# A change to a kernel

A Trainium2 kernel in raw Bass. Each change is traced through the code before it is run; then its result is given, and at the end why.

## The inputs

The reference program's inputs, by name, type and shape:

~~~text
x: float32 [32, 64, 512]
ctx_4096: float32 [32, 64, 512]
mask_1x1xSxS2_ff0: float32 [1, 1, 64, 64]
g_xattn: float32 [1]
g_ffn: float32 [1]
L0_xattn_Wq: float32 [4096, 512]
L0_xattn_Wk: float32 [1024, 512]
L0_xattn_Wv: float32 [1024, 512]
L0_xattn_Wo: float32 [512, 4096]
L0_xattn_q_norm_w: float32 [128]
L0_xattn_k_norm_w: float32 [128]
L0_ffn_gate_w: float32 [16, 512]
L0_ffn_w_gate_up: float32 [16, 256, 512]
L0_ffn_w_down: float32 [16, 512, 128]
L0_ffn_shared_w_gate_up: float32 [1024, 512]
L0_ffn_shared_w_down: float32 [512, 512]
~~~

## The kernel

This version passes the check below. Parts that the changes do not touch are left out, as marked.

~~~python
from contextlib import ExitStack
import numpy as np
import concourse.bass as bass
from concourse import mybir
F32 = mybir.dt.float32
F32R = mybir.dt.float32r
BF16 = mybir.dt.bfloat16
I32 = mybir.dt.int32
U32 = mybir.dt.uint32
ALU = mybir.AluOpType
ACT = mybir.ActivationFunctionType
AX = mybir.AxisListType.X
P = 128
B, S, D = 32, 64, 512
T = B * S
KD = D // P
H, KVH, HD = 32, 8, 128
HG = H // KVH
NT = T // P
CT = 2 * P
NC = T // CT
CB = CT // S
STEPS = KVH * NC
E, EI = 16, 128
SI = 512
NB = (2 * T + E * (P - 1)) // P
PAIRS = (NB - 3) // 2
YT = 8
EPS = 1e-5
LN2_GROUPS = ((0, 8), (8, 14), (14, 16))
KV_PIECES = ((0, 1024), (1024, 2048), (2048, 4096), (4096, 6144), (6144, 8192))
def build(nc, x, ctxT, wk, wv, w_att, w_shd, mask, g_x, g_f, q_w, k_w, gate, w_gu, w_dn, out):
    kbuf = nc.dram_tensor("kbuf", [STEPS, P, CT], F32, kind="Internal").ap()
    vbuf = nc.dram_tensor("vbuf", [STEPS, P, CT], F32, kind="Internal").ap()
    h2buf = nc.dram_tensor("h2buf", [T, D], F32, kind="Internal").ap()
    ybuf = nc.dram_tensor("ybuf", [NB * P, D], F32, kind="Internal").ap()
    k_st = kbuf.rearrange("(g c) p (b t) -> c b p g t", g=KVH, b=2)
    v_st = vbuf.rearrange("(g c) p (b t) -> c b p g t", g=KVH, b=2)
    h2_t = h2buf.rearrange("(n p) d -> n p d", p=P)
    y_t = ybuf.rearrange("(n p) d -> n p d", p=P)
    with ExitStack() as ctx:
        def sb(name, shape, dt=F32, stack=ctx):
            return stack.enter_context(nc.sbuf_tensor(name, shape, dt))
        def sem(name):
            return ctx.enter_context(nc.semaphore(name))
# ... lines 46 to 63 left out
            hT = sb("hT", [P, NC, 2, KD, CT], F32R, a)
# ... lines 65 to 67 left out
        with ExitStack() as a:
            W = [[sb(f"w{p}{'hl'[q]}", [P, 4096], F32R, a) for q in range(2)] for p in range(2)]
# ... lines 70 to 98 left out
            ve1 = sb("ve1", [P, 1], F32, a)
            rs1 = sb("rs1", [P, 1], F32, a)
        with ExitStack() as a:
            qs = sb("qs", [P, 2, CB, 2, S], F32, a)
            sq = sb("sq", [P, 2, CB, 2, S], F32, a)
            pb = sb("pb", [P, 8, S], F32, a)
            sst = sb("sst", [P, 8, 32], F32, a)
            sb("below_draw", [P, 1280], F32, a)
            pt = [sb(f"pt{'hl'[q]}", [P, 2, HG * S], F32R, a) for q in range(2)]
            ah = sb("ah", [P, 2, HG, 2, S], F32R, a)
            al = sb("al", [P, 2, HG, 2, S], F32R, a)
            kt = sb("kt", [P, CB, S], F32, a)
            vt = sb("vt", [P, 2, HD], F32, a)
            wraw = sb("wraw", [P, 512], F32, a)
            vhl = [sb(f"vt{'hl'[q]}", [P, 2, HD], F32R, a) for q in range(2)]
            ones32 = sb("ones32", [P, 32], F32, a)
# ... lines 115 to 165 left out
        xt3 = (sgt[0], aft[0])
        xg = (*xg01, aft[0], sgt[0])
        PS = [ctx.enter_context(nc.psum_tensor(f"ps{q}", [P, 512], F32)) for q in range(8)]
# ... lines 169 to 179 left out
        w0_in, w_hi, w_lo, acc_zero = sem("w0_in"), sem("w_hi"), sem("w_lo"), sem("acc_zero")
        wr_in, kt_in, vt_in = sem("wr_in"), sem("kt_in"), sem("vt_in")
        q_done, q_copy, q_sq, ss_done, q_var, q_rt = (
            sem("q_done"), sem("q_copy"), sem("q_sq"), sem("ss_done"), sem("q_var"), sem("q_rt"))
        s_done, s_scaled, s_masked, s_max, s_sub, s_exp, s_sum, s_rcp, p_ready = (
            sem("s_done"), sem("s_scaled"), sem("s_masked"), sem("s_max"), sem("s_sub"), sem("s_exp"),
            sem("s_sum"), sem("s_rcp"), sem("p_ready"))
        ss_turned, v_split, pT_hi = sem("ss_turned"), sem("v_split"), sem("pT_hi")
        pT_done, pT_evac, pv_done, a_hi, a_lo, o_done, acc_done = (
            sem("pT_done"), sem("pT_evac"), sem("pv_done"), sem("a_hi"), sem("a_lo"), sem("o_done"),
            sem("acc_done"))
        x3_in, x1_done, st_done, mv_done, var3, rt3, nb_ok, h2_done, h2_act, h2_stored, h2T_done, h2T_hi, h2T_lo = (
            [sem("x3_in0"), sem("x3_in1")], sem("x1_done"), sem("st_done"), sem("mv_done"), sem("var3"), sem("rt3"),
            sem("nb_ok"), sem("h2_done"), sem("h2_act"), [sem(f"h2_stored{q}") for q in range(4)], sem("h2T_done"), sem("h2T_hi"), sem("h2T_lo"))
# ... lines 194 to 213 left out
        def _(sp):
# ... lines 215 to 247 left out
            sp.wait_ge(v_stored, 16 * NT + 16)
            sp.wait_ge(k_stored, 16 * NT + 16)
            sp.wait_ge(hT_lo, NT)
            sp.dma_start(kt[:].rearrange("p b t -> p (b t)"), kbuf[0]).then_inc(kt_in, 16)
            sp.dma_start(vt[:].rearrange("p b t -> p (b t)"), vbuf[0]).then_inc(vt_in, 16)
            sp.dma_start(graw[:], gate).then_inc(g_in, 16)
            def next_loads(i, x_tiles=None):
                sp.wait_ge(s_done, i + 1)
                sp.dma_start(kt[:].rearrange("p b t -> p (b t)"), kbuf[i + 1]).then_inc(kt_in, 16)
                sp.wait_ge(v_split, 2 * i + 2)
                sp.dma_start(vt[:].rearrange("p b t -> p (b t)"), vbuf[i + 1]).then_inc(vt_in, 16)
                if x_tiles is not None:
                    x_tiles()
                sp.wait_ge(w_hi, i + 8)
                sp.wait_ge(w_lo, i + 8)
                sp.dma_start(wraw[:], w_att[i + NC]).then_inc(wr_in, 16)
            with sp.Fori(0, STEPS - NC) as i:
                next_loads(i)
            next_loads(STEPS - NC)
            sp.dma_start(xt3[0][:], x[0]).then_inc(x3_in[0], 16)
            sp.dma_start(xt3[1][:], x[1]).then_inc(x3_in[1], 16)
            next_loads(STEPS - NC + 1)
            with sp.Fori(0, NC - 3) as t:
                def x_tiles():
                    for q in range(2):
                        sp.wait_ge(x1_done, 2 * t + 1 + q)
                        sp.dma_start(xt3[q][:], x[2 * t + 2 + q]).then_inc(x3_in[q], 16)
                next_loads(t + STEPS - NC + 2, x_tiles)
            sp.wait_ge(w_hi, STEPS + 7)
            sp.wait_ge(w_lo, STEPS + 7)
            sp.dma_start(wraw[:], w_att[STEPS - 1 + NC]).then_inc(wr_in, 16)
            for n in range(2 * (NC - 2), NT):
                sp.wait_ge(x1_done, n - 1)
                sp.dma_start(xt3[n % 2][:], x[n]).then_inc(x3_in[n % 2], 16)
            for q in range(4):
                sp.wait_ge(h2_done, q + 1)
# ... lines 284 to 293 left out
            def load_gate_up(c, done=wgu_in):
                sp.wait_ge(gu_done, 8 * c + 8)
                sp.dma_start(wgu[:, bass.ds(4 * c, 4), :],
                             w_gu[bass.ds(4 * c, 4)].rearrange("e p n -> p e n")).then_inc(done, 16)
# ... lines 298 to 305 left out
            def store_block(b, q):
                sp.wait_ge(ye_ok, b + 3)
                sp.dma_start(y_t[b], ye[q][:]).then_inc(y_st[q], 16)
# ... lines 309 to 323 left out
        def _(pool):
# ... lines 325 to 353 left out
            def inverse_root(j):
                pool.wait_ge(q_var, j + 1)
                pool.tensor_tensor(qr[:], qv[:], mhalf[:, 0:8], ALU.pow).then_inc(q_rt, 1)
# ... lines 357 to 398 left out
            for n in range(NT):
                if n >= YT:
                    pool.wait_ge(add2, n - YT + 1)
                for s in range(2):
                    pool.indirect_dma_start(y[s][n % YT][:], None, ybuf,
                                            bass.IndirectOffsetOnAxis(sli[:, s, n:n + 1], 0)).then_inc(y_in[s][n % YT], 16)
        def group_of(n):
            return 1 + sum(n >= n1 for n0, n1 in LN2_GROUPS)
        def h2_ready(n):
            if n < 4:
                return h2_done, n + 1
            return (h2_done, 5 + (n - 5) // 2) if n % 2 else (h2_act, 1 + (n - 4) // 2)
        def pv_view(bp, b2):
            return PS[4 + b2][:, bp * 256:(bp + 1) * 256].rearrange("p (h s) -> p h s", s=S)
        def split_product(pe, dst, l_hi, l_lo, r_hi, r_lo, first, last):
            pe.matmul(dst, l_hi, r_lo, start=first, stop=False)
            pe.matmul(dst, l_lo, r_hi, start=False, stop=False)
            return pe.matmul(dst, l_hi, r_hi, start=False, stop=last)
        @block.tensor
        def _(pe):
# ... lines 419 to 454 left out
                            for q in range(4):
                                mm = pe.transpose(PS[4 + j][:, q * P:(q + 1) * P], kn[:, 4 * j + q, :], ident[:])
                            mm.then_inc(kT_done, 1)
            def q_head(hp, h, chunk, w):
                for k in range(KD):
                    c0 = k * 512 + (2 * hp + h) * P
                    hc = [hT[:, bass.ds(chunk, 1), x_, k, :].rearrange("p a t -> p (a t)") for x_ in range(2)]
                    mm = split_product(pe, PS[hp][:, h * CT:(h + 1) * CT], w[0][:, c0:c0 + P],
                                       w[1][:, c0:c0 + P], hc[0], hc[1], k == 0, k == KD - 1)
                return mm
            def scores(j):
                pe.wait_ge(q_copy, 2 * j + 2)
                pe.wait_ge(kt_in, 16 * j + 16)
                for hp in range(2):
                    for b in range(CB):
                        for h in range(2):
                            mm = pe.matmul(PS[3][h * S:(h + 1) * S, (CB * hp + b) * S:(CB * hp + b + 1) * S],
                                           qs[:, hp, b, h], kt[:, b, :], start=True, stop=True)
                mm.then_inc(s_done, 1)
            def q_sums(j):
                pe.wait_ge(q_sq, 2 * j + 2)
                squares = sq[:].rearrange("p a b h s -> p (a b) (h s)")
                for r in range(4):
                    rows = slice(32 * r, 32 * r + 32)
                    mm = pe.matmul(PS[2][rows, 0:256], ones32[:], squares[:, :, rows], start=True, stop=True)
                mm.then_inc(ss_done, 1)
            def project_out(bp, w_o, heads):
                for h in heads:
                    c0 = 2048 + h * 512
                    lh, ll = (t[:, bp, h].rearrange("p b s -> p (b s)") for t in (ah, al))
                    mm = split_product(pe, PS[6 + bp][:], lh, ll, w_o[0][:, c0:c0 + 512],
                                       w_o[1][:, c0:c0 + 512], h == 0, h == HG - 1)
                if heads[-1] == HG - 1:
                    mm.then_inc(o_done, 1)
            def transpose_probs(i):
                for m in range(4):
                    if m % 2 == 0:
                        pe.wait_ge(p_ready, 2 * i + 1 + m // 2)
                    src = pb[:, CB * (m // 2) + 2 * (m % 2):CB * (m // 2) + 2 * (m % 2) + 2, :]
                    mm = pe.transpose(PS[2 + m % 2][:, m // 2 * P:(m // 2 + 1) * P], src.rearrange("p b s -> p (b s)"), ident[:])
                mm.then_inc(pT_done, 1)
            def probs_v(i):
                pe.wait_ge(v_split, 2 * i + 2)
                pe.wait_ge(a_hi, 4 * i + 4)
                pe.wait_ge(a_lo, 4 * i + 4)
                for bp in range(2):
                    pe.wait_ge(pT_hi, 2 * i + 1 + bp)
                    pe.wait_ge(pT_evac, 2 * i + 1 + bp)
                    for z, (v_part, p_part) in enumerate(((0, 1), (1, 0), (0, 0))):
                        for b2 in range(2):
                            rows = slice(b2 * S, (b2 + 1) * S)
                            mm = pe.matmul(PS[4 + b2][:, bp * 256:(bp + 1) * 256], vhl[v_part][rows, bp, :],
                                           pt[p_part][rows, bp, :], start=(z == 0), stop=(z == 2))
                            if bp == 1 and z == 2:
                                mm.then_inc(pv_done, 1)
            def step(i, chunk_q, w_q, w_o, w_before, q_ready, o_ready):
                if q_ready is not None:
                    pe.wait_ge(w_lo, q_ready)
                pe.wait_ge(q_sq, 2 * i + 1)
                q_head(0, 0, chunk_q, w_q)
                q_head(0, 1, chunk_q, w_q).then_inc(q_done, 1)
                pe.wait_ge(q_sq, 2 * i + 2)
                q_head(1, 0, chunk_q, w_q)
                transpose_probs(i)
                q_head(1, 1, chunk_q, w_q).then_inc(q_done, 1)
                probs_v(i)
                scores(i + 1)
                q_sums(i + 1)
                pe.wait_ge(acc_done, 2 * i + 1)
                project_out(1, w_before, (0, 1, 2, 3))
                pe.wait_ge(w_lo, o_ready)
                pe.wait_ge(a_hi, 4 * i + 6)
                pe.wait_ge(a_lo, 4 * i + 6)
                pe.wait_ge(acc_done, 2 * i + 2)
                project_out(0, w_o, (0, 1, 2, 3))
            pe.wait_ge(w_lo, 4)
            for hp in range(2):
                q_head(hp, 0, 0, W[0])
                q_head(hp, 1, 0, W[0]).then_inc(q_done, 1)
            scores(0)
            pe.wait_ge(acc_zero, 4)
            q_sums(0)
            def group(i0, p, last=False):
                step(i0, 1, W[p], W[p], W[1 - p], None, i0 + 8)
                with pe.Fori(0, NC - 2) as t:
                    step(i0 + 1 + t, t + 2, W[p], W[p], W[p], None, i0 + 8)
                if not last:
                    step(i0 + NC - 1, 0, W[1 - p], W[p], W[p], i0 + 12, i0 + 8)
            with pe.Fori(0, KVH // 2 - 1) as gg:
                for p in range(2):
                    group(2 * NC * gg + NC * p, p)
            group(STEPS - 2 * NC, 0)
            group(STEPS - NC, 1, last=True)
            pe.wait_ge(acc_done, 2 * STEPS - 1)
            pe.wait_ge(a_hi, 4 * STEPS)
            pe.wait_ge(a_lo, 4 * STEPS)
            project_out(1, W[1], (0, 1, 2, 3))
            transpose_probs(STEPS - 1)
            probs_v(STEPS - 1)
            pe.wait_ge(a_hi, 4 * STEPS + 2)
            pe.wait_ge(a_lo, 4 * STEPS + 2)
            pe.wait_ge(acc_done, 2 * STEPS)
            project_out(0, W[1], (0, 1, 2, 3))
            pe.wait_ge(a_hi, 4 * STEPS + 4)
            pe.wait_ge(a_lo, 4 * STEPS + 4)
            pe.wait_ge(acc_done, 2 * STEPS + 1)
            project_out(1, W[1], (0, 1, 2, 3))
            pe.wait_ge(g_lo_ok, 1)
# ... lines 563 to 594 left out
            def down(c, it, tl):
                c0, ts = it * 512, slice(tl * P, (tl + 1) * P)
                return split_product(pe, PS[4 * (c % 2) + tl][:], act_hl[:, c, it, 0, ts], act_hl[:, c, it, 1, ts],
                                     dn_hi[:, c0:c0 + 512], dn_lo[:, c0:c0 + 512], it == 0, it == 3)
# ... lines 599 to 648 left out
            def expert_T(b, j):
                pe.wait_ge(xg_in[j], 4 * (b - j) + 16)
                for k in range(KD):
                    mm = pe.transpose(PS[j % 2][:, k * P:(k + 1) * P], xg[j][:, k * P:(k + 1) * P], ident[:])
                mm.then_inc(xgT_done, 1)
# ... lines 654 to 720 left out
        def _(act):
# ... lines 722 to 732 left out
            def split_first(slices):
                for z in slices:
                    act.copy(W[0][0][:, z * 512:(z + 1) * 512], accf[:, z * 512:(z + 1) * 512]).then_inc(w_hi, 1)
# ... lines 736 to 765 left out
            act.wait_ge(v_stored, 16 * NT + 16)
            act.wait_ge(k_stored, 16 * NT + 16)
            act.wait_ge(hT_lo, NT)
            q_view = lambda hp: PS[hp][:].rearrange("p (h b s) -> p b h s", h=2, b=CB)
            def q_out(hp, j):
                act.wait_ge(q_done, 2 * j + 1 + hp)
                act.copy(qs[:, hp], q_view(hp)).then_inc(q_copy, 1)
            def squares(hp, j):
                act.wait_ge(ss_done, j + 1)
                act.activation(sq[:, hp], q_view(hp), ACT.Square).then_inc(q_sq, 1)
            def exps(j):
                for hp in range(2):
                    act.wait_ge(s_sub, 2 * j + 1 + hp)
                    act.activation(pb[:, CB * hp:CB * hp + CB, :], pb[:, CB * hp:CB * hp + CB, :], ACT.Exp).then_inc(
                        s_exp, 1)
            for hp in range(2):
                q_out(hp, 0)
                squares(hp, 0)
            split_first(range(4, 8))
            exps(0)
            def probs_hi(i):
                act.wait_ge(pT_done, i + 1)
                for bp in range(2):
                    act.copy(pt[0][:, bp, :], PS[2 + bp][:, 0:HG * S]).then_inc(pT_hi, 1)
            def a_hi_tile(i, bp):
                if bp == 1:
                    act.wait_ge(o_done, 2 * i + 1)
                    act.wait_ge(a_lo, 4 * i + 6)
                for b2 in range(2):
                    act.wait_ge(pv_done, 2 * i + 3 + b2)
                    act.copy(ah[:, bp, :, b2, :], pv_view(bp, b2)).then_inc(a_hi, 1)
            def split_slice(i, w, sl):
                act.wait_ge(wr_in, 16 * i + 16)
                act.copy(w[0][:, bass.ds(sl * 512, 512)] if not isinstance(sl, int) else
                         w[0][:, sl * 512:(sl + 1) * 512], wraw[:]).then_inc(w_hi, 1)
            def act_step(i, w, sl):
                act.wait_ge(s_done, i + 1)
                q_out(0, i + 1)
                squares(0, i + 1)
                probs_hi(i)
                q_out(1, i + 1)
                squares(1, i + 1)
                a_hi_tile(i, 0)
                a_hi_tile(i, 1)
                split_slice(i, w, sl)
                exps(i + 1)
            with act.Fori(0, KVH // 2 - 1) as gg:
                for p in range(2):
                    i0 = 2 * NC * gg + NC * p
                    with act.Fori(0, NC) as t:
                        act_step(i0 + t, W[1 - p], t)
            act.wait_ge(g_in, 16)
            act.wait_ge(const_dve, 2)
            act.copy(g_hl[:, :, 0:E], graw[:].rearrange("p (k e) -> p k e", k=KD)).then_inc(g_hi_ok, 1)
            for p in range(2):
                i0 = STEPS - 2 * NC + NC * p
                with act.Fori(0, NC - p) as t:
                    act_step(i0 + t, W[1 - p], t)
            probs_hi(STEPS - 1)
            a_hi_tile(STEPS - 1, 0)
            a_hi_tile(STEPS - 1, 1)
            split_slice(STEPS - 1, W[0], NC - 1)
            for n in range(NT):
                act.wait_ge(h2T_done, n + 1)
                act.copy(hT[:, n // 2, 0, :, (n % 2) * P:(n % 2 + 1) * P],
# ... lines 831 to 837 left out
            for c in range(4):
                act.wait_ge(lg_done, c + 1)
                act.copy(lgT[:, c * 512:(c + 1) * 512], PS[4 + c][0:E, :]).then_inc(lg_evac, 1)
                act.copy(lgT2[:, c * 512:(c + 1) * 512], PS[4 + c][2 * E:3 * E, :]).then_inc(lg_evac, 1)
            def xT_out(b, q):
                act.wait_ge(xgT_done, b + 1)
                act.copy(xgT[q][:].rearrange("p k t -> p (k t)"), PS[q][:]).then_inc(xgT_evac, 1)
            def silu_shared(c, first=False):
                for it in range(4):
# ... lines 847 to 859 left out
            def silu(b, q):
                act.wait_ge(eg_done, b + 1)
                act.activation(sge[:], PS[2 + q][:, 0:EI], ACT.Silu).then_inc(e_sil, 1)
# ... lines 863 to 880 left out
        def _(dve):
# ... lines 882 to 940 left out
            def add_out(count, bp, tile):
                dve.wait_ge(o_done, count)
                dst = accf[:, bass.ds(tile * D, D)] if not isinstance(tile, int) else \
                    accf[:, tile * D:(tile + 1) * D]
                dve.tensor_tensor(dst, PS[6 + bp][:], dst, ALU.add).then_inc(acc_done, 1)
            def a_rest(i, bp):
                for b2 in range(2):
                    dve.wait_ge(a_hi, 4 * i + 5 + 2 * bp + b2)
                    dve.tensor_tensor(al[:, bp, :, b2, :], pv_view(bp, b2), ah[:, bp, :, b2, :],
                                      ALU.subtract).then_inc(a_lo, 1)
            def softmax(j, *meanwhile):
                per_row = lambda t: t[:].unsqueeze(2).to_broadcast([P, 8, S])
                dve.wait_ge(ss_done, j + 2)
                dve.transpose(sst[:].rearrange("p b r -> p (b r)"), PS[2][:, 0:256]).then_inc(ss_turned, 1)
                dve.wait_ge(ss_turned, j + 1)
                dve.tensor_scalar(qv[:], sst[:, :, 0], HD * EPS, None, ALU.add).then_inc(q_var, 1)
                half = lambda t, hp: t[:, CB * hp:CB * hp + CB, :]
                half_row = lambda t, hp: t[:, CB * hp:CB * hp + CB].unsqueeze(2).to_broadcast([P, CB, S])
                if meanwhile:
                    meanwhile[0]()
                dve.wait_ge(q_rt, j + 1)
                dve.wait_ge(s_done, j + 1)
                dve.tensor_tensor(pb[:], PS[3][:].rearrange("p (b s) -> p b s", s=S), per_row(qr),
                                  ALU.mult).then_inc(s_scaled, 1)
                dve.wait_ge(s_scaled, j + 1)
                dve.tensor_tensor(pb[:], pb[:], maskb[:].unsqueeze(1).to_broadcast([P, 8, S]),
                                  ALU.add).then_inc(s_masked, 1)
                dve.wait_ge(s_masked, j + 1)
                dve.tensor_reduce(mx[:], pb[:], AX, ALU.max).then_inc(s_max, 1)
                dve.wait_ge(s_max, j + 1)
                for hp in range(2):
                    dve.tensor_tensor(half(pb, hp), half(pb, hp), half_row(mx, hp), ALU.subtract).then_inc(s_sub, 1)
                if meanwhile:
                    meanwhile[1]()
                dve.wait_ge(s_exp, 2 * j + 2)
                dve.tensor_reduce(sm[:], pb[:], AX, ALU.add).then_inc(s_sum, 1)
                dve.wait_ge(s_sum, j + 1)
                dve.reciprocal(rc[:], sm[:]).then_inc(s_rcp, 1)
                dve.wait_ge(s_rcp, j + 1)
                for hp in range(2):
                    dve.tensor_tensor(half(pb, hp), half(pb, hp), half_row(rc, hp), ALU.mult).then_inc(p_ready, 1)
            def probs_lo(i):
                for bp in range(2):
                    dve.wait_ge(pT_hi, 2 * i + 1 + bp)
                    dve.tensor_tensor(pt[1][:, bp, :], PS[2 + bp][:, 0:HG * S], pt[0][:, bp, :],
                                      ALU.subtract).then_inc(pT_evac, 1)
            def slice_lo(i, w, sl):
                dve.wait_ge(w_hi, i + 9)
                ws = bass.ds(sl * 512, 512) if not isinstance(sl, int) else slice(sl * 512, (sl + 1) * 512)
                dve.tensor_tensor(w[1][:, ws], wraw[:], w[0][:, ws], ALU.subtract).then_inc(w_lo, 1)
            def residual(n, b):
                row = acc[:, n, :] if isinstance(n, int) else acc[:, bass.ds(n, 1), :].rearrange("p a d -> p (a d)")
                st = st3[:, n, :] if isinstance(n, int) else st3[:, bass.ds(n, 1), :].rearrange("p a d -> p (a d)")
                dve.wait_ge(x3_in[b], 8 * (n - b) + 16)
                dve.scalar_tensor_tensor(out=row, in0=row, scalar=tg[:, 0:1], in1=xt3[b][:],
                                         op0=ALU.mult, op1=ALU.add).then_inc(x1_done, 1)
                dve.wait_ge(x1_done, n + 1)
                dve.bn_stats(st, row).then_inc(st_done, 1)
            def dve_step(i, w, sl, tile, tile_before, complete=(None, None)):
                probs_lo(i)
                if complete[0] is not None:
                    residual(complete[0], 1)
                a_rest(i, 0)
                if complete[1] is not None:
                    residual(complete[1], 0)
                def while_root():
                    add_out(2 * i + 1, 1, tile_before)
                    a_rest(i, 1)
                softmax(i + 1, while_root, lambda: add_out(2 * i + 2, 0, tile))
                slice_lo(i, w, sl)
            dve.wait_ge(v_stored, 16 * NT + 16)
            dve.wait_ge(k_stored, 16 * NT + 16)
            softmax(0, lambda: rest_first(range(4, 8)), lambda: None)
            dve.wait_ge(pool_const, 7)
            dve.tensor_copy(trib[:], tri[:]).then_inc(tri_ok, 1)
            dve.memset(g_hl[:].rearrange("p k e -> p (k e)").bitcast(F32), 0.0).then_inc(const_dve, 1)
            dve.wait_ge(acc_zero, 5)
            def group(i0, p):
                dve_step(i0, W[1 - p], 0, 0, NT - 1)
                with dve.Fori(0, NC - 2) as t:
                    dve_step(i0 + 1 + t, W[1 - p], t + 1, 2 * t + 2, 2 * t + 1)
                dve_step(i0 + NC - 1, W[1 - p], NC - 1, NT - 2, NT - 3)
            with dve.Fori(0, KVH // 2 - 1) as gg:
                for p in range(2):
                    group(2 * NC * gg + NC * p, p)
            dve.wait_ge(g_hi_ok, 1)
            dve.wait_ge(const_dve, 2)
            dve.tensor_tensor(g_hl[:, :, 2 * E:3 * E], graw[:].rearrange("p (k e) -> p k e", k=KD), g_hl[:, :, 0:E],
                              ALU.subtract).then_inc(g_lo_ok, 1)
            group(STEPS - 2 * NC, 0)
            i0 = STEPS - NC
            dve_step(i0, W[0], 0, 0, NT - 1)
            dve.wait_ge(const_act, 1)
            dve_step(i0 + 1, W[0], 1, 2, 1, (None, 0))
            with dve.Fori(0, NC - 3) as t:
                dve_step(i0 + 2 + t, W[0], t + 2, 2 * t + 4, 2 * t + 3, (2 * t + 1, 2 * t + 2))
            def statistics(z):
                n0, n1 = LN2_GROUPS[z]
                for n in range(n0, n1):
                    dve.wait_ge(st_done, n + 1)
                    dve.bn_aggr(mv3[:, n, :], st3[:, n, :]).then_inc(mv_done, 1)
                dve.wait_ge(mv_done, n1)
                dve.tensor_scalar(ve3[:, n0:n1], mv3[:, n0:n1, 1], EPS, None, ALU.add).then_inc(var3, 1)
            def normalise(n):
                dve.wait_ge(rt3, group_of(n))
                if n >= 4:
                    dve.wait_ge(h2_stored[n % 4], 16 * (n // 4) + 16)
                dve.tensor_scalar(h2[n % 4][:], acc[:, n, :], mv3[:, n, 0:1], rs3[:, n:n + 1], ALU.subtract,
                                  ALU.mult).then_inc(h2_done, 1)
            def shift(z):
                ts = slice(*LN2_GROUPS[z])
                dve.wait_ge(rt3, z + 1)
                dve.scalar_tensor_tensor(out=nb3[:, ts], in0=mv3[:, ts, 0], scalar=-1.0, in1=rs3[:, ts],
                                         op0=ALU.mult, op1=ALU.mult).then_inc(nb_ok, 1)
            def h2T_rest(n):
                dve.wait_ge(h2T_hi, n + 1)
                part = [hT[:, n // 2, x_, :, (n % 2) * P:(n % 2 + 1) * P] for x_ in range(2)]
                dve.tensor_tensor(part[1], PS[n % 4][:].rearrange("p (k t) -> p k t", k=KD), part[0],
                                  ALU.subtract).then_inc(h2T_lo, 1)
            i = STEPS - 1
            add_out(2 * i + 1, 1, 13)
            probs_lo(i)
            statistics(0)
            a_rest(i, 0)
            a_rest(i, 1)
            residual(11, 1)
            residual(12, 0)
            for n in range(4):
                normalise(n)
            shift(0)
            dve.wait_ge(acc_done, 2 * i + 3)
            residual(13, 1)
            statistics(1)
            slice_lo(i, W[0], NC - 1)
            add_out(2 * i + 2, 0, 14)
            dve.wait_ge(acc_done, 2 * i + 4)
            residual(14, 0)
            add_out(2 * i + 3, 1, 15)
            shift(1)
            for n in range(4):
                h2T_rest(n)
                if n % 2:
                    normalise(n + 4)
            dve.wait_ge(acc_done, 2 * i + 5)
            residual(15, 1)
            statistics(2)
# ... lines 1087 to 1100 left out
            def link(ins):
                links[0] += 1
                ins.then_inc(rt_dve, 1)
                dve.wait_ge(rt_dve, links[0])
# ... lines 1105 to 1184 left out
            def gated(b, q):
                dve.wait_ge(e_sil, b + 1)
                dve.tensor_tensor(acte[:], PS[2 + q][:, EI:2 * EI], sge[:], ALU.mult).then_inc(e_act, 1)
# ... lines 1188 to 1245 left out
def kernel(**inputs):
# ... lines 1247 to 1250 left out
    pt = np.ascontiguousarray
    def by_k(w):
        return w.reshape(w.shape[0], KD, P).transpose(2, 1, 0)
    def halves(w):
        return pt(by_k(w).reshape(P, KD, 2, 512).transpose(0, 2, 1, 3).reshape(P, 4096))
# ... lines 1256 to 1277 left out
    aps = {k: nc.dram_tensor(f"in_{k}", v.shape, mybir.dt.from_np(v.dtype), kind="ExternalInput").ap()
           for k, v in arrays.items()}
    out = nc.dram_tensor("out_0", (NT, P, D), F32, kind="ExternalOutput").ap()
# ... lines 1281 to 1284 left out
~~~

## The check

Each version is built for the chip and then run in the instruction-level simulator with its race detector on. The run must end, and the outputs must be finite and agree with the reference within bounds. A version can fail by a data race, a semaphore race, a deadlock, NaN or inf, wrong values, a read of memory that it has not written, or a refusal by the build. The simulator fills memory that was never written with NaN and refuses most reads of bytes that still belong to an earlier tile.

## Change 1, to the kernel above

~~~diff
--- before.py
+++ after.py
@@ -34,6 +34,7 @@
     vbuf = nc.dram_tensor("vbuf", [STEPS, P, CT], F32, kind="Internal").ap()
     h2buf = nc.dram_tensor("h2buf", [T, D], F32, kind="Internal").ap()
     ybuf = nc.dram_tensor("ybuf", [NB * P, D], F32, kind="Internal").ap()
+    k_pair = kbuf.rearrange("(d c) p n -> d p c n", c=2)
     k_st = kbuf.rearrange("(g c) p (b t) -> c b p g t", g=KVH, b=2)
     v_st = vbuf.rearrange("(g c) p (b t) -> c b p g t", g=KVH, b=2)
     h2_t = h2buf.rearrange("(n p) d -> n p d", p=P)
@@ -99,15 +100,14 @@
             ve1 = sb("ve1", [P, 1], F32, a)
             rs1 = sb("rs1", [P, 1], F32, a)
         with ExitStack() as a:
-            qs = sb("qs", [P, 2, CB, 2, S], F32, a)
-            sq = sb("sq", [P, 2, CB, 2, S], F32, a)
+            qs = sb("qs", [P, 2, 2 * CB, S], F32, a)
+            sq = sb("sq", [P, 2, 2 * CB, S], F32, a)
             pb = sb("pb", [P, 8, S], F32, a)
             sst = sb("sst", [P, 8, 32], F32, a)
-            sb("below_draw", [P, 1280], F32, a)
-            pt = [sb(f"pt{'hl'[q]}", [P, 2, HG * S], F32R, a) for q in range(2)]
+            pt = [sb(f"pt{'hl'[q]}", [P, 4, HG * S], F32R, a) for q in range(2)]
             ah = sb("ah", [P, 2, HG, 2, S], F32R, a)
             al = sb("al", [P, 2, HG, 2, S], F32R, a)
-            kt = sb("kt", [P, CB, S], F32, a)
+            kt = sb("kt", [P, 2 * CB, S], F32, a)
             vt = sb("vt", [P, 2, HD], F32, a)
             wraw = sb("wraw", [P, 512], F32, a)
             vhl = [sb(f"vt{'hl'[q]}", [P, 2, HD], F32R, a) for q in range(2)]
@@ -248,35 +248,35 @@
             sp.wait_ge(v_stored, 16 * NT + 16)
             sp.wait_ge(k_stored, 16 * NT + 16)
             sp.wait_ge(hT_lo, NT)
-            sp.dma_start(kt[:].rearrange("p b t -> p (b t)"), kbuf[0]).then_inc(kt_in, 16)
+            def load_k(d):
+                sp.dma_start(kt[:].rearrange("p (c b) t -> p c (b t)", c=2),
+                             k_pair[d]).then_inc(kt_in, 16)
+            load_k(0)
             sp.dma_start(vt[:].rearrange("p b t -> p (b t)"), vbuf[0]).then_inc(vt_in, 16)
             sp.dma_start(graw[:], gate).then_inc(g_in, 16)
-            def next_loads(i, x_tiles=None):
-                sp.wait_ge(s_done, i + 1)
-                sp.dma_start(kt[:].rearrange("p b t -> p (b t)"), kbuf[i + 1]).then_inc(kt_in, 16)
-                sp.wait_ge(v_split, 2 * i + 2)
-                sp.dma_start(vt[:].rearrange("p b t -> p (b t)"), vbuf[i + 1]).then_inc(vt_in, 16)
-                if x_tiles is not None:
-                    x_tiles()
+            def next_loads(d, odd, x_tiles=()):
+                i = 2 * d + odd
                 sp.wait_ge(w_hi, i + 8)
                 sp.wait_ge(w_lo, i + 8)
                 sp.dma_start(wraw[:], w_att[i + NC]).then_inc(wr_in, 16)
-            with sp.Fori(0, STEPS - NC) as i:
-                next_loads(i)
-            next_loads(STEPS - NC)
-            sp.dma_start(xt3[0][:], x[0]).then_inc(x3_in[0], 16)
-            sp.dma_start(xt3[1][:], x[1]).then_inc(x3_in[1], 16)
-            next_loads(STEPS - NC + 1)
-            with sp.Fori(0, NC - 3) as t:
-                def x_tiles():
-                    for q in range(2):
-                        sp.wait_ge(x1_done, 2 * t + 1 + q)
-                        sp.dma_start(xt3[q][:], x[2 * t + 2 + q]).then_inc(x3_in[q], 16)
-                next_loads(t + STEPS - NC + 2, x_tiles)
+                if odd:
+                    sp.wait_ge(s_done, i + 1)
+                    load_k(d + 1)
+                for n in x_tiles:
+                    if n >= 2:
+                        sp.wait_ge(x1_done, n - 1)
+                    sp.dma_start(xt3[n % 2][:], x[n]).then_inc(x3_in[n % 2], 16)
+                sp.wait_ge(v_split, 2 * i + 2)
+                sp.dma_start(vt[:].rearrange("p b t -> p (b t)"), vbuf[i + 1]).then_inc(vt_in, 16)
+            with sp.Fori(0, (STEPS - NC) // 2) as d:
+                for odd in range(2):
+                    next_loads(d, odd)
+            for t in range(NC - 1):
+                next_loads((STEPS - NC) // 2 + t // 2, t % 2, {0: (), 1: (0, 1), 2: ()}.get(t, (2 * t - 4, 2 * t - 3)))
             sp.wait_ge(w_hi, STEPS + 7)
             sp.wait_ge(w_lo, STEPS + 7)
             sp.dma_start(wraw[:], w_att[STEPS - 1 + NC]).then_inc(wr_in, 16)
-            for n in range(2 * (NC - 2), NT):
+            for n in range(2 * (NC - 3), NT):
                 sp.wait_ge(x1_done, n - 1)
                 sp.dma_start(xt3[n % 2][:], x[n]).then_inc(x3_in[n % 2], 16)
             for q in range(4):
@@ -410,6 +410,10 @@
             return (h2_done, 5 + (n - 5) // 2) if n % 2 else (h2_act, 1 + (n - 4) // 2)
         def pv_view(bp, b2):
             return PS[4 + b2][:, bp * 256:(bp + 1) * 256].rearrange("p (h s) -> p h s", s=S)
+        def pT_view(q):
+            return PS[2 + q][:, 0:2 * P].rearrange("p (m n) -> p m n", m=2)
+        def pt_view(x_, q, hp):
+            return pt[x_][:].rearrange("p (m q) n -> p m q n", q=2)[:, :, q, hp * P:(hp + 1) * P]
         def split_product(pe, dst, l_hi, l_lo, r_hi, r_lo, first, last):
             pe.matmul(dst, l_hi, r_lo, start=first, stop=False)
             pe.matmul(dst, l_lo, r_hi, start=False, stop=False)
@@ -455,28 +459,28 @@
                             for q in range(4):
                                 mm = pe.transpose(PS[4 + j][:, q * P:(q + 1) * P], kn[:, 4 * j + q, :], ident[:])
                             mm.then_inc(kT_done, 1)
-            def q_head(hp, h, chunk, w):
-                for k in range(KD):
+            def q_head(h, hp, pair, w, ks=range(KD)):
+                for k in ks:
                     c0 = k * 512 + (2 * hp + h) * P
-                    hc = [hT[:, bass.ds(chunk, 1), x_, k, :].rearrange("p a t -> p (a t)") for x_ in range(2)]
-                    mm = split_product(pe, PS[hp][:, h * CT:(h + 1) * CT], w[0][:, c0:c0 + P],
-                                       w[1][:, c0:c0 + P], hc[0], hc[1], k == 0, k == KD - 1)
+                    hc = [hT[:, bass.ds(2 * pair, 2), x_, k, :] for x_ in range(2)]
+                    mm = split_product(pe, PS[h][:], w[0][:, c0:c0 + P], w[1][:, c0:c0 + P], hc[0], hc[1],
+                                       k == 0, k == KD - 1)
                 return mm
-            def scores(j):
+            def scores(d, hp):
+                j = 2 * d + hp
                 pe.wait_ge(q_copy, 2 * j + 2)
-                pe.wait_ge(kt_in, 16 * j + 16)
-                for hp in range(2):
-                    for b in range(CB):
-                        for h in range(2):
-                            mm = pe.matmul(PS[3][h * S:(h + 1) * S, (CB * hp + b) * S:(CB * hp + b + 1) * S],
-                                           qs[:, hp, b, h], kt[:, b, :], start=True, stop=True)
+                pe.wait_ge(kt_in, 16 * d + 16)
+                for b in range(2 * CB):
+                    for h in range(2):
+                        mm = pe.matmul(PS[3][h * S:(h + 1) * S, b * S:(b + 1) * S], qs[:, h, b], kt[:, b, :],
+                                       start=True, stop=True)
                 mm.then_inc(s_done, 1)
             def q_sums(j):
                 pe.wait_ge(q_sq, 2 * j + 2)
-                squares = sq[:].rearrange("p a b h s -> p (a b) (h s)")
                 for r in range(4):
-                    rows = slice(32 * r, 32 * r + 32)
-                    mm = pe.matmul(PS[2][rows, 0:256], ones32[:], squares[:, :, rows], start=True, stop=True)
+                    s0 = 32 * (r % 2)
+                    mm = pe.matmul(PS[2][32 * r:32 * r + 32, 0:256], ones32[:], sq[:, r // 2, :, s0:s0 + 32],
+                                   start=True, stop=True)
                 mm.then_inc(ss_done, 1)
             def project_out(bp, w_o, heads):
                 for h in heads:
@@ -490,71 +494,84 @@
                 for m in range(4):
                     if m % 2 == 0:
                         pe.wait_ge(p_ready, 2 * i + 1 + m // 2)
-                    src = pb[:, CB * (m // 2) + 2 * (m % 2):CB * (m // 2) + 2 * (m % 2) + 2, :]
+                    src = pb[:, 2 * m:2 * m + 2, :]
                     mm = pe.transpose(PS[2 + m % 2][:, m // 2 * P:(m // 2 + 1) * P], src.rearrange("p b s -> p (b s)"), ident[:])
                 mm.then_inc(pT_done, 1)
-            def probs_v(i):
-                pe.wait_ge(v_split, 2 * i + 2)
-                pe.wait_ge(a_hi, 4 * i + 4)
-                pe.wait_ge(a_lo, 4 * i + 4)
+            def probs_v(r, part):
+                pe.wait_ge(v_split, 2 * r + 2)
+                pe.wait_ge(a_hi, 4 * r + 4)
+                pe.wait_ge(a_lo, 4 * r + 4)
                 for bp in range(2):
-                    pe.wait_ge(pT_hi, 2 * i + 1 + bp)
-                    pe.wait_ge(pT_evac, 2 * i + 1 + bp)
+                    if part == 0:
+                        pe.wait_ge(pT_hi, 2 * r + 3 + bp)
+                        pe.wait_ge(pT_evac, 2 * r + 3 + bp)
                     for z, (v_part, p_part) in enumerate(((0, 1), (1, 0), (0, 0))):
                         for b2 in range(2):
                             rows = slice(b2 * S, (b2 + 1) * S)
                             mm = pe.matmul(PS[4 + b2][:, bp * 256:(bp + 1) * 256], vhl[v_part][rows, bp, :],
-                                           pt[p_part][rows, bp, :], start=(z == 0), stop=(z == 2))
+                                           pt[p_part][rows, 2 * part + bp, :], start=(z == 0), stop=(z == 2))
                             if bp == 1 and z == 2:
                                 mm.then_inc(pv_done, 1)
-            def step(i, chunk_q, w_q, w_o, w_before, q_ready, o_ready):
+            def outputs(r, w_before, w_o, o_ready=None):
+                pe.wait_ge(acc_done, 2 * r + 1)
+                project_out(1, w_before, (0, 1, 2, 3))
+                if o_ready is not None:
+                    pe.wait_ge(w_lo, o_ready)
+                pe.wait_ge(a_hi, 4 * r + 6)
+                pe.wait_ge(a_lo, 4 * r + 6)
+                pe.wait_ge(acc_done, 2 * r + 2)
+                project_out(0, w_o, (0, 1, 2, 3))
+            def step(d, odd, pair_q, w_q, w_before, w_o, q_ready=None, o_ready=None, first=False):
+                i = 2 * d + odd
                 if q_ready is not None:
                     pe.wait_ge(w_lo, q_ready)
                 pe.wait_ge(q_sq, 2 * i + 1)
-                q_head(0, 0, chunk_q, w_q)
-                q_head(0, 1, chunk_q, w_q).then_inc(q_done, 1)
+                q_head(0, 1 - odd, pair_q, w_q).then_inc(q_done, 1)
                 pe.wait_ge(q_sq, 2 * i + 2)
-                q_head(1, 0, chunk_q, w_q)
+                q_head(1, 1 - odd, pair_q, w_q, (0, 1))
+                if not odd and not first:
+                    probs_v(i - 1, 1)
                 transpose_probs(i)
-                q_head(1, 1, chunk_q, w_q).then_inc(q_done, 1)
-                probs_v(i)
-                scores(i + 1)
+                q_head(1, 1 - odd, pair_q, w_q, (2, 3)).then_inc(q_done, 1)
+                if odd:
+                    probs_v(i - 1, 0)
+                pe.wait_ge(pT_evac, 2 * i + 2)
+                scores(d + odd, 1 - odd)
                 q_sums(i + 1)
-                pe.wait_ge(acc_done, 2 * i + 1)
-                project_out(1, w_before, (0, 1, 2, 3))
-                pe.wait_ge(w_lo, o_ready)
-                pe.wait_ge(a_hi, 4 * i + 6)
-                pe.wait_ge(a_lo, 4 * i + 6)
-                pe.wait_ge(acc_done, 2 * i + 2)
-                project_out(0, w_o, (0, 1, 2, 3))
+                if not first:
+                    outputs(i - 1, w_before, w_o, o_ready)
             pe.wait_ge(w_lo, 4)
-            for hp in range(2):
-                q_head(hp, 0, 0, W[0])
-                q_head(hp, 1, 0, W[0]).then_inc(q_done, 1)
-            scores(0)
+            for h in range(2):
+                q_head(h, 0, 0, W[0]).then_inc(q_done, 1)
+            scores(0, 0)
             pe.wait_ge(acc_zero, 4)
             q_sums(0)
-            def group(i0, p, last=False):
-                step(i0, 1, W[p], W[p], W[1 - p], None, i0 + 8)
-                with pe.Fori(0, NC - 2) as t:
-                    step(i0 + 1 + t, t + 2, W[p], W[p], W[p], None, i0 + 8)
+            def group(d0, p, first=False, last=False):
+                i0 = 2 * d0
+                step(d0, 0, 0, W[p], W[1 - p], W[1 - p], first=first)
+                step(d0, 1, 1, W[p], W[1 - p], W[p], o_ready=i0 + 8)
+                with pe.Fori(0, NC // 2 - 2) as t:
+                    step(d0 + 1 + t, 0, t + 1, W[p], W[p], W[p])
+                    step(d0 + 1 + t, 1, t + 2, W[p], W[p], W[p])
+                step(d0 + NC // 2 - 1, 0, NC // 2 - 1, W[p], W[p], W[p])
                 if not last:
-                    step(i0 + NC - 1, 0, W[1 - p], W[p], W[p], i0 + 12, i0 + 8)
+                    step(d0 + NC // 2 - 1, 1, 0, W[1 - p], W[p], W[p], q_ready=i0 + 12)
+            group(0, 0, first=True)
             with pe.Fori(0, KVH // 2 - 1) as gg:
                 for p in range(2):
-                    group(2 * NC * gg + NC * p, p)
-            group(STEPS - 2 * NC, 0)
-            group(STEPS - NC, 1, last=True)
-            pe.wait_ge(acc_done, 2 * STEPS - 1)
-            pe.wait_ge(a_hi, 4 * STEPS)
-            pe.wait_ge(a_lo, 4 * STEPS)
+                    group(NC // 2 + NC * gg + NC // 2 * p, 1 - p)
+            group((STEPS - NC) // 2, 1, last=True)
+            r = STEPS - 2
+            pe.wait_ge(acc_done, 2 * r + 1)
             project_out(1, W[1], (0, 1, 2, 3))
             transpose_probs(STEPS - 1)
-            probs_v(STEPS - 1)
-            pe.wait_ge(a_hi, 4 * STEPS + 2)
-            pe.wait_ge(a_lo, 4 * STEPS + 2)
-            pe.wait_ge(acc_done, 2 * STEPS)
+            probs_v(r, 0)
+            pe.wait_ge(a_hi, 4 * r + 6)
+            pe.wait_ge(a_lo, 4 * r + 6)
+            pe.wait_ge(acc_done, 2 * r + 2)
             project_out(0, W[1], (0, 1, 2, 3))
+            probs_v(r + 1, 1)
+            outputs(r + 1, W[1], W[1])
             pe.wait_ge(a_hi, 4 * STEPS + 4)
             pe.wait_ge(a_lo, 4 * STEPS + 4)
             pe.wait_ge(acc_done, 2 * STEPS + 1)
@@ -766,27 +783,26 @@
             act.wait_ge(v_stored, 16 * NT + 16)
             act.wait_ge(k_stored, 16 * NT + 16)
             act.wait_ge(hT_lo, NT)
-            q_view = lambda hp: PS[hp][:].rearrange("p (h b s) -> p b h s", h=2, b=CB)
-            def q_out(hp, j):
-                act.wait_ge(q_done, 2 * j + 1 + hp)
-                act.copy(qs[:, hp], q_view(hp)).then_inc(q_copy, 1)
-            def squares(hp, j):
+            def q_out(h, j):
+                act.wait_ge(q_done, 2 * j + 1 + h)
+                act.copy(qs[:, h].rearrange("p b s -> p (b s)"), PS[h][:]).then_inc(q_copy, 1)
+            def squares(h, j):
                 act.wait_ge(ss_done, j + 1)
-                act.activation(sq[:, hp], q_view(hp), ACT.Square).then_inc(q_sq, 1)
+                act.activation(sq[:, h].rearrange("p b s -> p (b s)"), PS[h][:], ACT.Square).then_inc(q_sq, 1)
             def exps(j):
                 for hp in range(2):
                     act.wait_ge(s_sub, 2 * j + 1 + hp)
                     act.activation(pb[:, CB * hp:CB * hp + CB, :], pb[:, CB * hp:CB * hp + CB, :], ACT.Exp).then_inc(
                         s_exp, 1)
-            for hp in range(2):
-                q_out(hp, 0)
-                squares(hp, 0)
+            for h in range(2):
+                q_out(h, 0)
+                squares(h, 0)
             split_first(range(4, 8))
             exps(0)
-            def probs_hi(i):
+            def probs_hi(i, hp):
                 act.wait_ge(pT_done, i + 1)
-                for bp in range(2):
-                    act.copy(pt[0][:, bp, :], PS[2 + bp][:, 0:HG * S]).then_inc(pT_hi, 1)
+                for q in range(2):
+                    act.copy(pt_view(0, q, hp), pT_view(q)).then_inc(pT_hi, 1)
             def a_hi_tile(i, bp):
                 if bp == 1:
                     act.wait_ge(o_done, 2 * i + 1)
@@ -798,33 +814,40 @@
                 act.wait_ge(wr_in, 16 * i + 16)
                 act.copy(w[0][:, bass.ds(sl * 512, 512)] if not isinstance(sl, int) else
                          w[0][:, sl * 512:(sl + 1) * 512], wraw[:]).then_inc(w_hi, 1)
-            def act_step(i, w, sl):
+            def act_step(d, odd, w, sl, first=False):
+                i = 2 * d + odd
                 act.wait_ge(s_done, i + 1)
                 q_out(0, i + 1)
                 squares(0, i + 1)
-                probs_hi(i)
+                probs_hi(i, odd)
                 q_out(1, i + 1)
                 squares(1, i + 1)
-                a_hi_tile(i, 0)
-                a_hi_tile(i, 1)
+                if not first:
+                    a_hi_tile(i - 1, 0)
+                    a_hi_tile(i - 1, 1)
                 split_slice(i, w, sl)
                 exps(i + 1)
+            def act_group(d0, p, t0=0):
+                with act.Fori(t0, NC // 2) as t:
+                    for odd in range(2):
+                        act_step(d0 + t, odd, W[1 - p], 2 * t + odd)
+            act_step(0, 0, W[1], 0, first=True)
+            act_step(0, 1, W[1], 1)
+            act_group(0, 0, 1)
             with act.Fori(0, KVH // 2 - 1) as gg:
                 for p in range(2):
-                    i0 = 2 * NC * gg + NC * p
-                    with act.Fori(0, NC) as t:
-                        act_step(i0 + t, W[1 - p], t)
+                    act_group(NC // 2 + NC * gg + NC // 2 * p, 1 - p)
             act.wait_ge(g_in, 16)
             act.wait_ge(const_dve, 2)
             act.copy(g_hl[:, :, 0:E], graw[:].rearrange("p (k e) -> p k e", k=KD)).then_inc(g_hi_ok, 1)
-            for p in range(2):
-                i0 = STEPS - 2 * NC + NC * p
-                with act.Fori(0, NC - p) as t:
-                    act_step(i0 + t, W[1 - p], t)
-            probs_hi(STEPS - 1)
+            for t in range(NC - 1):
+                act_step((STEPS - NC + t) // 2, t % 2, W[0], t)
+            probs_hi(STEPS - 1, 1)
+            a_hi_tile(STEPS - 2, 0)
+            a_hi_tile(STEPS - 2, 1)
+            split_slice(STEPS - 1, W[0], NC - 1)
             a_hi_tile(STEPS - 1, 0)
             a_hi_tile(STEPS - 1, 1)
-            split_slice(STEPS - 1, W[0], NC - 1)
             for n in range(NT):
                 act.wait_ge(h2T_done, n + 1)
                 act.copy(hT[:, n // 2, 0, :, (n % 2) * P:(n % 2 + 1) * P],
@@ -979,10 +1002,10 @@
                 dve.wait_ge(s_rcp, j + 1)
                 for hp in range(2):
                     dve.tensor_tensor(half(pb, hp), half(pb, hp), half_row(rc, hp), ALU.mult).then_inc(p_ready, 1)
-            def probs_lo(i):
-                for bp in range(2):
-                    dve.wait_ge(pT_hi, 2 * i + 1 + bp)
-                    dve.tensor_tensor(pt[1][:, bp, :], PS[2 + bp][:, 0:HG * S], pt[0][:, bp, :],
+            def probs_lo(i, hp):
+                for q in range(2):
+                    dve.wait_ge(pT_hi, 2 * i + 1 + q)
+                    dve.tensor_tensor(pt_view(1, q, hp), pT_view(q), pt_view(0, q, hp),
                                       ALU.subtract).then_inc(pT_evac, 1)
             def slice_lo(i, w, sl):
                 dve.wait_ge(w_hi, i + 9)
@@ -996,17 +1019,23 @@
                                          op0=ALU.mult, op1=ALU.add).then_inc(x1_done, 1)
                 dve.wait_ge(x1_done, n + 1)
                 dve.bn_stats(st, row).then_inc(st_done, 1)
-            def dve_step(i, w, sl, tile, tile_before, complete=(None, None)):
-                probs_lo(i)
+            def dve_step(d, odd, w, sl, tile_before, tile, complete=(None, None), first=False):
+                i = 2 * d + odd
+                probs_lo(i, odd)
                 if complete[0] is not None:
                     residual(complete[0], 1)
-                a_rest(i, 0)
+                if not first:
+                    a_rest(i - 1, 0)
                 if complete[1] is not None:
                     residual(complete[1], 0)
                 def while_root():
-                    add_out(2 * i + 1, 1, tile_before)
-                    a_rest(i, 1)
-                softmax(i + 1, while_root, lambda: add_out(2 * i + 2, 0, tile))
+                    if not first:
+                        add_out(2 * i - 1, 1, tile_before)
+                        a_rest(i - 1, 1)
+                def while_exp():
+                    if not first:
+                        add_out(2 * i, 0, tile)
+                softmax(i + 1, while_root, while_exp)
                 slice_lo(i, w, sl)
             dve.wait_ge(v_stored, 16 * NT + 16)
             dve.wait_ge(k_stored, 16 * NT + 16)
@@ -1015,25 +1044,27 @@
             dve.tensor_copy(trib[:], tri[:]).then_inc(tri_ok, 1)
             dve.memset(g_hl[:].rearrange("p k e -> p (k e)").bitcast(F32), 0.0).then_inc(const_dve, 1)
             dve.wait_ge(acc_zero, 5)
-            def group(i0, p):
-                dve_step(i0, W[1 - p], 0, 0, NT - 1)
-                with dve.Fori(0, NC - 2) as t:
-                    dve_step(i0 + 1 + t, W[1 - p], t + 1, 2 * t + 2, 2 * t + 1)
-                dve_step(i0 + NC - 1, W[1 - p], NC - 1, NT - 2, NT - 3)
+            def group(d0, p, first=False):
+                dve_step(d0, 0, W[1 - p], 0, NT - 3, NT - 2, first=first)
+                dve_step(d0, 1, W[1 - p], 1, NT - 1, 0)
+                with dve.Fori(0, NC // 2 - 1) as t:
+                    dve_step(d0 + 1 + t, 0, W[1 - p], 2 * t + 2, 4 * t + 1, 4 * t + 2)
+                    dve_step(d0 + 1 + t, 1, W[1 - p], 2 * t + 3, 4 * t + 3, 4 * t + 4)
+            group(0, 0, first=True)
             with dve.Fori(0, KVH // 2 - 1) as gg:
                 for p in range(2):
-                    group(2 * NC * gg + NC * p, p)
+                    group(NC // 2 + NC * gg + NC // 2 * p, 1 - p)
             dve.wait_ge(g_hi_ok, 1)
             dve.wait_ge(const_dve, 2)
             dve.tensor_tensor(g_hl[:, :, 2 * E:3 * E], graw[:].rearrange("p (k e) -> p k e", k=KD), g_hl[:, :, 0:E],
                               ALU.subtract).then_inc(g_lo_ok, 1)
-            group(STEPS - 2 * NC, 0)
-            i0 = STEPS - NC
-            dve_step(i0, W[0], 0, 0, NT - 1)
+            d0 = (STEPS - NC) // 2
+            dve_step(d0, 0, W[0], 0, NT - 3, NT - 2)
+            dve_step(d0, 1, W[0], 1, NT - 1, 0)
             dve.wait_ge(const_act, 1)
-            dve_step(i0 + 1, W[0], 1, 2, 1, (None, 0))
-            with dve.Fori(0, NC - 3) as t:
-                dve_step(i0 + 2 + t, W[0], t + 2, 2 * t + 4, 2 * t + 3, (2 * t + 1, 2 * t + 2))
+            dve_step(d0 + 1, 0, W[0], 2, 1, 2, (None, 0))
+            for t in range(3, NC - 1):
+                dve_step(d0 + t // 2, t % 2, W[0], t, 2 * t - 3, 2 * t - 2, (2 * t - 5, 2 * t - 4))
             def statistics(z):
                 n0, n1 = LN2_GROUPS[z]
                 for n in range(n0, n1):
@@ -1058,16 +1089,25 @@
                 dve.tensor_tensor(part[1], PS[n % 4][:].rearrange("p (k t) -> p k t", k=KD), part[0],
                                   ALU.subtract).then_inc(h2T_lo, 1)
             i = STEPS - 1
+            add_out(2 * i - 1, 1, 11)
+            probs_lo(i, 1)
+            statistics(0)
+            a_rest(i - 1, 0)
+            a_rest(i - 1, 1)
+            residual(9, 1)
+            residual(10, 0)
+            add_out(2 * i, 0, 12)
+            a_rest(i, 0)
+            normalise(0)
+            normalise(1)
             add_out(2 * i + 1, 1, 13)
-            probs_lo(i)
-            statistics(0)
-            a_rest(i, 0)
             a_rest(i, 1)
+            normalise(2)
+            normalise(3)
+            shift(0)
             residual(11, 1)
+            dve.wait_ge(acc_done, 2 * i + 2)
             residual(12, 0)
-            for n in range(4):
-                normalise(n)
-            shift(0)
             dve.wait_ge(acc_done, 2 * i + 3)
             residual(13, 1)
             statistics(1)
~~~

### Trace

1. Hunks in order.
- `k_pair` views `kbuf` as pairs of chunks.
- `qs`, `sq` become [P,2,8,S]. `below_draw` goes, `pt` doubles to four slots, `kt` doubles.
- SP: one K load per pair; wraw, x and V loads are reordered.
- `pT_view`, `pt_view` are added.
- PE: `q_head` covers one head over a chunk pair (N=512); `scores`, `q_sums`, `transpose_probs`, `probs_v` are re-indexed; `outputs(r)` runs one step late, r=i-1.
- ACT: `q_out`, `squares`, `probs_hi`, `a_hi_tile(i-1)` and the loops.
- DVE: `probs_lo`, `dve_step`, the loops and the tail.

2. Space. Removed: 1280*4 = 5120 B. Added: each `pt` part 2048 to 4096 B (+4096 for both), `kt` 1024 to 2048 B (+1024). The net is 0, so `vt` and everything after keep their addresses. `ah`, `al` and the start of `kt` move down 1024 B, and `pt` occupies the old padding. Does a tensor of another scope use that padding while `pt` lives? Lines 115 to 165 are left out; this stays open.

3. Shapes. `q_head`: moving `hT[:, bass.ds(2*pair,2), x_, k, :]` is [P,2,256], output `PS[h][:]` is 512 fp32, one bank, which the Trainium skill's PSUM page permits. Splitting k into (0,1) and (2,3) keeps start at k=0 and stop at k=3; the transposes and `probs_v` between them write banks 2 to 5, so no zero region of bank 1 is cleared. `scores`: `qs[:,h,b]` against `kt[:,b,:]`, 8 blocks times 2 heads, fills rows h*64 and columns b*64. `q_sums`: r//2 is the head and 32*(r%2) the query half, so row 32r matches the score row. Each shape is legal.

4. Layout of probabilities. Transpose m takes blocks 2m, 2m+1 into PS[2+m%2], column block m//2. Blocks 0..3 are chunk 0, so m//2 is the chunk and m%2 is bp. `pt_view(x,q,hp)` writes slots (chunk,q), columns hp*128. `probs_v` reads `2 * part + bp` over all 256 columns, four heads. Correct.

5. Q schedule. Step i makes j=i+1: even steps use hp 1 of the same pair, odd steps hp 0 of the next. For group 0: pairs 0,1; loop t=0: 1,2; t=1: 2,3; then 3; then 0 with `W[1 - p]`. Its `q_ready=i0+12` is the initial 8 plus slices of steps i0 to i0+3. `squares(h,j)` waits ss_done j+1; q_out waits s_done i+1, so qs has been consumed. PE guards PS[0], PS[1] by q_sq 2i+1 and 2i+2. Closed.

6. K loads. Odd i=2d+1 waits `s_done` 2d+2, both scores of pair d. `scores(d,hp)` waits kt_in 16d+16. Last: i=61 loads pair 31 of 32. i=63 loads none.

7. Can `scores` overwrite PS[3] before evacuation? In an even step `probs_v` no longer waits pT. The new `pe.wait_ge(pT_evac, 2 * i + 2)` closes it: probs_lo follows pT_hi, so both readers of banks 2 and 3 are done. It also makes `probs_v(i-1,1)` in the next step safe, since both hp halves were evacuated before.

8. `pt` reuse. Even step i rewrites columns 0:128 after pT_done i+1; `probs_v(i-1,1)` is issued before those transposes, and matmuls complete in program order by the Trainium skill's TensorE page. Odd step rewrites 128:256; the reads of the old contents ended in the step before. Part 0 waits pT_evac 2r+3+bp = 2i+1+bp, the right bank.

9. Output counts. PE needs acc_done 2r+1 before project_out(1) and 2r+2 before project_out(0). With add_out counts 2r+1 and 2r+2 these constants fit an initial value of 2, as in the passing code. Step 1 (r=0): project_out(1) makes o_done 1, add_out(1,1,15); project_out(0) makes 2, add_out(2,0,0). `a_hi_tile(0,1)` waits o_done 1 and a_lo 6; a_rest(0,0) gives 6. Step 0 skips all of this on PE, ACT and DVE alike.

10. Tiles. Step t of a group handles chunk t-1's even tile 2t-2 and chunk t-2's odd tile 2t-3. Start: 13,14; then 15,0; loop t=0: 1,2 and 3,4; t=2: 9,10 and 11,12. Weights: step i0 uses the old W twice, i0+1 uses old then new. Slice 4 of the old W is overwritten only at act step i0+4, whose s_done wait follows those reads. Closed.

11. x tiles in the last group. SP t=1 loads 0,1; t=3 loads 2,3 waiting x1_done 1,2; t=6 loads 8,9; then 10 to 15. DVE: residual 0 at t=2, (1,2) at t=3, (7,8) at t=6, tail 9,10. At t=3 tile 2 is issued after x1_done 1, so residual 2 is not blocked by SP's later wait for 2. Tile 1 was added at step 2 and tile 2 at step 2, with many completed DVE waits between. No cycle.

12. Tail, i=63, r=62. PE: project_out(1) makes o_done 125; DVE add_out(125,1,11). probs_v(62,0) waits pT_evac 127 and 128, given by probs_lo. project_out(0) makes 126; add_out(126,0,12). probs_v(63,1) waits a_hi and a_lo 256, made by the r=62 tiles. ACT's split_slice(63) waits wr_in 1024; SP loads it after w_hi, w_lo 71, the end of step 62. outputs(63) makes 127, 128, then the last makes 129. DVE continues with tiles 13, 14, 15. acc_done waits 2i+2 and 2i+3 cover tiles 12 and 13. statistics(0) needs st_done 8: residual 8 ran at t=6. Does early `normalise(0)` meet a live `pt`? a_rest(i,0) waits a_hi 4i+6, behind both pv_done of the last probs_v, so `pt` is dead. Closed for `pt`.

13. V. `vt` for i+1 waits v_split 2i+2, and `probs_v(r)` waits 2r+2. The body of `split_v` and its place beside `inverse_root` on its queue are left out. pv_done counts per r are unchanged. If a split of r+1 stood before inverse_root(r+1) on Pool, odd steps would block, because probs_v(r,0) now follows transpose_probs(r+1). With the root first: the split of 1 follows probs_v(0) in step 1, and root 2 comes later in step 1. No printed line decides between the two.

14. Parity and ranges. Groups 1 to 6 run with `1 - p` at d0 = 4+8gg+4p, 4 to 24; the last is d0=28 with W[1]. ACT and DVE use the same sets; ACT's group 0 is steps 0, 1 and Fori 1..3. The gate split now follows seven groups on both engines, so its handshake still matches.

15. Weighing. All printed counts, banks, tiles and weights agree from the first trip to the last. The riskiest new access is the write of `PS[3]` by `scores` after `probs_v` lost its pT waits; `pe.wait_ge(pT_evac, 2 * i + 2)` closes it. Open are the padding's aliases and Pool's order, neither shown as a fault. The forecast is a pass.

Verdict before the run: it passes the check (chance of passing: 70 in 100).

### Result

The version failed with a data race.

~~~text
RaceCondition: Single-core race (core 0)
READ(ah) without proper synchronization with prior op WRITE(ah) which is Activation instruction #953, but this READ is only synchronized with Activation instructions through #952.
Prior Instruction I-7225 : ACT TensorCopy wait:S[pv_done]>=125 out=[dt.float32r@ah_set+512:[[1024, 128], [128, 4], [1, 64]]] in=[dt.float32@ps4_set+256:[[512, 128], [1, 256]]]  update:S[a_hi]++1
Current Instruction I-4565 :  PE Matmult wait:S[acc_done]>=125 out=[dt.float32@ps7_set:[[512, 128], [1, 512]]] in=[dt.float32r@w1l_set+2048:[[4096, 128], [1, 512]], dt.float32r@ah_set+512:[[1024, 128], [1, 128]]] start_tensor_calc=True stop_tensor_calc=False tile_size=(128, 128) tile_position=(0, 0) 
~~~

## Trying a fix

The PE matmul waiting `acc_done` 125 is the first of the tail's `project_out(1, W[1], ...)`, with r=62, and reads `ah` at offset 512, bp=1. The ACT write waiting `pv_done` 125 = 2*61+3 is `a_hi_tile(61, 1)`, b2=0. From a start of 4, round 61 brings `a_hi` and `a_lo` to 252. In `step`, `outputs(i - 1, ...)` follows `probs_v(i - 1, ...)`, whose 4r+4 waits cover round r-1. The tail puts its first projection before `probs_v(r, 0)`, and the change deleted the waits that stood there; `acc_done` 125 covers only an addition made before `a_rest(61, 1)`. PE needs both counts 4r+4, because `al` is equally exposed. `outputs(r + 1, ...)` follows `probs_v(r + 1, 1)`, and the last projection has its own waits, so the slip occurs once.

~~~diff
--- before.py
+++ after.py
@@ -563,4 +563,6 @@
             group((STEPS - NC) // 2, 1, last=True)
             r = STEPS - 2
+            pe.wait_ge(a_hi, 4 * r + 4)
+            pe.wait_ge(a_lo, 4 * r + 4)
             pe.wait_ge(acc_done, 2 * r + 1)
             project_out(1, W[1], (0, 1, 2, 3))
~~~

Both waits ask for 252, reached by `a_hi_tile(61, 1)` and `a_rest(61, 1)` in step 62. Those need `o_done` 123, which PE issues in that step, so nothing waits on the tail and no cycle arises. Space and increments are unchanged. The remaining risk is a second fault in the later tail, such as the unseen aliases of the moved `ah`, `al` and `pt`. The recounted tail waits agree, so a pass is likely. Chance of passing: 82 in 100.

The patched version passed the check.

The run confirms that the two waits clear the reported race and that no later fault shows; the patched version was not run on a chip. It cures the fault: PE now reads slot 1 after its writers. No overlap that was safe is given up, and the change stays whole. The `a_lo` wait alone implies the `a_hi` one, since `a_rest` waits for each copy; neither was tested alone. No other printed place needs mending. The starts of 4 for `a_hi` and `a_lo` and of 2 for `acc_done` are set in left-out lines; they are inferred from the printed waits, such as that of `a_rest(0, 0)` for an `a_hi` of 5 after one copy.

## Why change 1 failed

The rule is that a read of what another engine has written must follow a wait that is met only after its operand's writers have finished, by their own count or by that of work ordered after them; a count of work that nothing orders after them will not do. `add_out` and the copies into slot 1 both follow the same `o_done`, and nothing orders the one against the other.

Before the change, `pe.wait_ge(a_hi, 4 * STEPS)` and its `a_lo` twin protected the tail's first projection. A chip could read stale `ah` or `al`: the Trainium skill's architecture page says engines synchronise only through semaphores.

The trace in hindsight. Step 12 went wrong. It wrote "PE: project_out(1) makes o_done 125" and passed on through DVE's `add_out(125,1,11)` to `probs_v(62,0)`, checking the counts that follow the call but never who had written the operands that it reads. Step 9's `acc_done` and `o_done` counts are true, but they do not put the reads of slot 1 after its writers. Step 15 was wrong to rest its forecast on the agreement of "all printed counts", which cannot show a wait that is missing.

The evidence was in the change's diff, which removes both tail waits and leaves only the `acc_done` wait. Listing PE's earlier waits on `a_hi` gives 250 from `outputs(61)`, short of what slot 1 needs; the next higher one, in `probs_v(r, 0)`, is issued after the reads.

`while_root` shows that `acc_done` 125 cannot stand in for `a_lo`, since its `add_out` precedes `a_rest(i - 1, 1)`. The open points on the padding and on Pool's order were not what failed: the patched version passes with both untouched.

To carry over. When a pipelined loop's peeled tail reorders calls, check for each moved read that a wait met only after its writers have finished still precedes it, especially where a wait inside a helper used to cover it and where explicit waits are deleted.
